# A change to a kernel

A Trainium2 kernel in raw Bass. Each change is traced through the code before it is run; then its result is given, and at the end why.

## The inputs

From the reference program:

~~~python
kernel_name = 'mk_adj_preln_d4_adj_512_a4b08d'
~~~

The reference program's inputs, by name, type and shape:

~~~text
x: float32 [2708, 512]
adj: float32 [2708, 2708]
L0_gnn_W: float32 [512, 512]
L0_gnn_a: float32 [1024, 1]
L0_gnn_wtrans: float32 [1024, 512]
L1_gnn_W: float32 [512, 512]
L1_gnn_a1: float32 [64, 8]
L1_gnn_a2: float32 [64, 8]
L1_gnn_a_ln: float32 [64]
L1_gnn_b_ln: float32 [64]
L2_gnn_W: float32 [512, 512]
L3_gnn_weight: float32 [512, 512]
L3_gnn_bias: float32 [512]
L3_gnn_node_w: float32 [512, 1]
L3_gnn_edge_w: float32 [512, 512]
~~~

## The kernel

This version passes the check below. Parts that the changes do not touch are left out, as marked.

~~~python
from contextlib import ExitStack
import concourse.bass as bass
from concourse import mybir
F32 = mybir.dt.float32
F16 = mybir.dt.float16
BF16 = mybir.dt.bfloat16
ALU = mybir.AluOpType
ACT = mybir.ActivationFunctionType
AXX = mybir.AxisListType.X
RMAX = bass.bass_isa.ReduceOp.max
RADD = bass.bass_isa.ReduceOp.add
P = 128
N = 2708
T = -(-N // P)
NP = T * P
LAST = N - (T - 1) * P
D = 512
KC = D // P
H = 8
DH = D // H
IB = T // 2
BW = 2 * P
BIG = 1e30
CLAMP = 1e28
WS = 64.0
# ... lines 26 to 28 left out
def free(t):
    return t + 1
def done(t):
    return t + 3
def ds(start, size):
    return bass.ds(start, size)
def wait_count(eng, sem, count, gate):
    eng.wait_ge(sem, count)
    eng.sem_inc(gate, 1)
class Kit:
    def __init__(self, nc, stack, prefix):
        self.nc, self.stack, self.prefix, self.semaphores = nc, stack, prefix, []
    def sb(self, name, shape, dt=F32, side=None):
        return self.stack.enter_context(self.nc.sbuf_tensor(f"{self.prefix}_{name}", [P] + list(shape), dt, side=side))
    def ps(self, name, shape, dt=F32):
        return self.stack.enter_context(self.nc.psum_tensor(f"{self.prefix}_{name}", [P] + list(shape), dt))
    def sems(self, names):
        made = [self.nc.alloc_semaphore(f"{self.prefix}_{n}") for n in names.split()]
        self.semaphores += made
        return made
# ... lines 49 to 51 left out
def flat(ap):
    return ap.rearrange("p o d -> p (o d)")
# ... lines 54 to 98 left out
    dve.tensor_scalar(w_hi[:], w[:], WS, None, ALU.mult).then_inc(s["w_hi"], 1)
    dve.wait_ge(s["w_hi"], 1)
    dve.scalar_tensor_tensor(w_lo[:], w[:], WS, w_hi[:], ALU.mult, ALU.subtract).then_inc(s["w_lo"], 1)
def split_product(pe, out, a_hi, a_lo, b_hi, b_lo, columns):
    for k in range(KC):
        pe.matmul(out, a_hi[:, k, :], b_hi[:, k, columns], start=(k == 0), stop=False, skip_group_check=True)
        pe.matmul(out, a_hi[:, k, :], b_lo[:, k, columns], start=False, stop=False, skip_group_check=True)
        last = pe.matmul(out, a_lo[:, k, :], b_hi[:, k, columns], start=False, stop=(k == KC - 1), skip_group_check=True)
    return last
# ... lines 108 to 179 left out
def answers(act, asked, answered, questions):
    for n, (out, function, of, scale) in enumerate(questions):
        act.wait_ge(asked, n + 1)
        act.activation(out, of, function, scale=scale).then_inc(answered, 1)
def setup(nc, dram, keep):
    with ExitStack() as stack:
        kit = Kit(nc, stack, "setup")
        (loaded, made) = kit.sems("loaded made")
# ... lines 188 to 201 left out
def prep0(nc, dram, keep):
    with ExitStack() as stack:
        kit = Kit(nc, stack, "p0")
        x_all, h = kit.sb("x_all", [T, D]), kit.sb("h", [2, D])
        hT_hi, hT_lo = kit.sb("hT_hi", [2, KC, P], F16), kit.sb("hT_lo", [2, KC, P], F16)
        w = kit.sb("w", [2, KC, D])
        w_hi, w_lo = kit.sb("w_hi", [2, KC, D], F16), kit.sb("w_lo", [2, KC, D], F16)
        wa = kit.sb("wa", [KC, 2])
        wa_hi, wa_lo = kit.sb("wa_hi", [KC, 2], F16), kit.sb("wa_lo", [KC, 2], F16)
        wo = kit.sb("wo", [2, 2, D], F16)
        wd_hi, wd_lo = kit.sb("wd_hi", [KC, 2 * H], F16), kit.sb("wd_lo", [KC, 2 * H], F16)
# ... lines 213 to 215 left out
        uvT = kit.sb("uvT", [P])
        tp = kit.ps("tp", [2, KC, P])
# ... lines 218 to 233 stand in the diff
        aln, bln = w[:, 1, 2, 0:DH], w[:, 1, 2, DH:2 * DH]
        wsum, wd = (w[:, 1, 3, n * P:n * P + KC * c].rearrange("p (k h) -> p k h", k=KC) for n, c in ((0, H), (1, 2 * H)))
        o_out = kit.sems("o_out0 o_out1")
        (w1_in, a12_in, ln_link, w1_hi_made, w1_lo_made, d_out) = kit.sems("w1_in a12_in ln_link w1_hi_made w1_lo_made d_out")
        x_t = tiles(dram["x0"])
# ... lines 239 to 245 stand in the diff
                    if c == 0:
                        sp.dma_start(wt[:], dram["w0t"].rearrange("(k p) n -> p k n", p=P)).then_inc(a_in, 16)
# ... lines 248 to 253 left out
                for n, name in enumerate(("a1", "a2")):
# ... lines 255 to 268 left out
                for i, part in enumerate((wd_hi, wd_lo)):
                    sp.dma_start(dram["w1s"][i].rearrange("p (k n) -> p k n", n=NX1)[:, :, D:NX1], part[:]).then_inc(d_out, 16)
                sp.wait_ge(uvt_copied, 1)
                sp.dma_start(dram["rows"][0:2 * T, :], uvT[0:2 * T, :]).then_inc(rows_out, 16)
                sp.wait_ge(rows_out, 16)
# ... lines 274 to 278 left out
            @block.scalar
            def _(act):
# ... lines 281 to 286 stand in the diff
                    act.wait_ge(tp_ready, done(t))
                    act.wait_ge(prod_done, free(t))
                    act.activation(hT_hi[:, b], tp[:, b], ACT.Copy).then_inc(hi_ready, 1)
                def finish(t, b):
                    act.wait_ge(prod_done, done(t))
                    act.activation(flat(z_hi[:, ds(t, 1), :]), main[:, b, :], ACT.Copy, scale=1 / WS).then_inc(z_hi_done, 1)
                def weights(c):
                    act.wait_ge(w_in[c], 16)
                    act.activation(w_hi[:, c], w[:, c], ACT.Copy, scale=WS).then_inc(w_hi_made, 1)
                def mask_rows(c):
                    act.wait_ge(piece_in[c], 16)
                    act.activation(am[:, c, :], a_rows[:, c, :], ACT.Copy, scale=BIG, bias=-BIG).then_inc(am_made, 1)
                def weights_1(k):
# ... lines 300 to 302 left out
                    act.activation(wo[:, k % 2, 0], w1[:, k], ACT.Copy, scale=WS).then_inc(w1_hi_made, 1)
                act.sem_inc(tp_ready, 2)
# ... lines 305 to 310 stand in the diff
                for m in range(KC):
                    for k in range(KC):
# ... lines 313 to 315 left out
                def transpose(t, b):
                    pe.wait_ge(h_ready, t + 1)
                    pe.wait_ge(lo_done, free(t))
                    for k in range(KC):
                        last = pe.transpose(tp[:, b, k, :], h[:, b, k * P:(k + 1) * P], keep["ident"][:])
                    last.then_inc(tp_ready, 1)
                def products(t, b):
                    pe.wait_ge(hi_ready, t + 1)
                    pe.wait_ge(lo_done, done(t))
                    pe.wait_ge(z_lo_done, free(t))
                    for half in range(2):
                        cols = slice(half * D, (half + 1) * D)
                        if isinstance(t, int) and t == 0:
                            pe.wait_ge(w_lo_made, half + 1)
                        split_product(pe, main[:, b, cols], hT_hi[:, b], hT_lo[:, b], w_hi[:, half], w_lo[:, half], slice(0, D))
                    if isinstance(t, int) and t == 0:
                        pe.wait_ge(wa_lo_made, 1)
                    pe.wait_ge(uv_done, done(t - 1))
# ... lines 334 to 351 stand in the diff
                    for b in range(2):
                        add(t + b, b)
            @block.vector
            def _(dve):
                def rest(c):
                    dve.wait_ge(w_hi_made, c + 1)
                    dve.scalar_tensor_tensor(w_lo[:, c], w[:, c], WS, w_hi[:, c], ALU.mult, ALU.subtract).then_inc(w_lo_made, 1)
                def weights_a():
# ... lines 360 to 362 left out
                    dve.tensor_scalar(wa_hi[:], wa[:], WS, None, ALU.mult).then_inc(wa_hi_made, 1)
                    dve.wait_ge(wa_hi_made, 1)
                    dve.scalar_tensor_tensor(wa_lo[:], wa[:], WS, wa_hi[:], ALU.mult, ALU.subtract).then_inc(wa_lo_made, 1)
# ... lines 366 to 386 left out
                def rest_1(k):
# ... lines 388 to 390 left out
                    dve.scalar_tensor_tensor(wo[:, k % 2, 1], w1[:, k], WS, wo[:, k % 2, 0], ALU.mult, ALU.subtract).then_inc(w1_lo_made, 1)
                def dots_split():
                    then(dve.tensor_scalar(wd_hi[:], wd, WS, None, ALU.mult))
                    dve.scalar_tensor_tensor(wd_lo[:], wd, WS, wd_hi[:], ALU.mult, ALU.subtract).then_inc(w1_lo_made, 1)
                def several(*acts):
                    return lambda: [act() for act in acts]
                def split(t, b):
                    dve.wait_ge(hi_ready, t + 1)
                    dve.tensor_tensor(hT_lo[:, b], tp[:, b], hT_hi[:, b], ALU.subtract).then_inc(lo_done, 1)
                def dots(t, b):
                    dve.wait_ge(prod_done, done(t))
                    dve.tensor_scalar(uv[:, :, ds(t, 1)], small[:, b, 0:2].unsqueeze(2), 1 / WS, None, ALU.mult).then_inc(uv_done, 1)
                def low(t, b):
                    dve.wait_ge(z_hi_done, t + 1)
                    dve.scalar_tensor_tensor(flat(z_lo[:, ds(t, 1), :]), main[:, b, :], 1 / WS, flat(z_hi[:, ds(t, 1), :]),
                                             ALU.mult, ALU.subtract).then_inc(z_lo_done, 1)
                here = lambda c: dve.wait_ge(x_in[c], 16)
                pipeline(dve, (0, dots), (2, split), (5, lambda t, b: moments(dve, t, b, x_all, stats, mv, std, s, gate)),
                         (4, lambda t, b: shift(dve, t, b, mv, std, rstd, nmr, h_ready, s, gate)), (0, low),
                         before=[(-3, lambda: rest(0)), (-1, lambda: rest(1)), (-1, weights_a), (2, bias_products), (4, several(lambda: centre(0), lambda: centre(1))),
# ... lines 411 to 418 stand in the diff
        kit = Kit(nc, stack, "m0")
        HJ, UNITS, HN = T // 2, IB * T, NP // 2
        RR, RS, RE, RM, RP = 2, 3, 2, 3, 5
        at32 = kit.sb("at32", [2, HJ, BW])
# ... lines 423 to 448 stand in the diff
        x_blocks = lambda name: dram[name].rearrange("(i q p) d -> i p q d", q=2, p=P)
        js = lambda half: slice(half * HJ, (half + 1) * HJ)
        with nc.Block() as block:
            @block.sync
            def _(sp):
# ... lines 454 to 457 left out
                    sp.dma_start(u_row[:, ib % 2, :], src.broadcast_to([P, BW])).then_inc(u_in[ib % 2], 16)
                def load_mask(ib, half):
# ... lines 460 to 466 stand in the diff
                def spread(ib):
                    sp.wait_ge(g_made, ib + 1)
                    sp.dma_start(dram["part2"][ib:ib + 1, :].rearrange("o (s q p) -> p (o s) q", s=2, p=P), g[:], allow_slow_non_contiguous=True).then_inc(g_out, 16)
# ... lines 470 to 479 left out
                    sp.wait_ge(x_made, ib + 1)
                    sp.dma_start(x_blocks("x1")[ib], x[:]).then_inc(x_out, 16)
# ... lines 482 to 489 stand in the diff
                        load_u(ib + 1)
                    load_x(max(ib - 1, 0)) if ib != 1 else None
# ... lines 492 to 502 left out
                sp.wait_ge(x_out, 16 * IB)
                for half in range(2):
# ... lines 505 to 520 stand in the diff
                                   scale=0.8).then_inc(r_made, 1)
                def exp(m):
                    j = m % T
# ... lines 524 to 526 left out
                    act.activation(e[:, m % RE, 0], sc[:, m % RS, 0], ACT.Exp, bias=keep["v02"][:, j:j + 1])
                    act.activation(e[:, m % RE, 1], sc[:, m % RS, 1], ACT.Exp, bias=negv[:, j:j + 1], scale=-1.0).then_inc(e_made, 1)
                def high(m):
                    act.wait_ge(pm_made, m + 1)
                    if m >= RP:
                        act.wait_ge(p_used, m - RP + 1)
                    act.activation(p_hi[:, m % RP], pm[:, m % RM], ACT.Copy).then_inc(hi_made, 1)
                def convert(m):
# ... lines 535 to 544 stand in the diff
                    n = 2 * ib + q
                    act.wait_ge(rden_made, ib + 1)
                    if ib > 0:
# ... lines 548 to 550 left out
                    act.activation(o[:, q], acc[:, n % 3, 1], ACT.Identity, scale=den[:, q, 1:2], bias=one[:, 0:1]).then_inc(o_made, 1)
# ... lines 552 to 560 left out
                def mask_rows(c):
# ... lines 562 to 564 left out
                    act.activation(am[:, c % 2, :], a_rows[:, c % 2, :], ACT.Copy, scale=BIG, bias=-BIG).then_inc(am_made, 1)
                act.sem_inc(am_made, 2)
                act.wait_ge(set_up, 1)
                act.wait_ge(v_made, 3)
# ... lines 569 to 597 left out
            def _(dve):
                def scores(m):
                    ib, j = divmod(m, T)
                    if m == 0:
                        dve.wait_ge(g_first, 1)
# ... lines 603 to 607 left out
                    dve.tensor_tensor(sc[:, m % RS], r[:, m % RR, :].unsqueeze(1).broadcast_to([P, 2, BW]), g_row[:, ib % 2],
                                      ALU.add).then_inc(sc_made, 1)
                def mask(m):
# ... lines 611 to 617 stand in the diff
                        dve.wait_ge(lo_made, m - RM + 1)
                    dve.scalar_tensor_tensor(pm[:, m % RM], e[:, m % RE], 1.0,
                                             at32[:, half, part, :].unsqueeze(1).broadcast_to([P, 2, BW]), ALU.min, ALU.mult).then_inc(pm_made, 1)
                def low(m):
# ... lines 622 to 628 stand in the diff
                        dve.wait_ge(o_made, 2 * ib)
                        dve.wait_ge(y_made, 2 * ib)
                    dve.scalar_tensor_tensor(den[:], iso[:, 2 * ib:2 * ib + 2].unsqueeze(2).broadcast_to([P, 2, 2]), float(N),
                                             rowsum[:, ib % 2, 0:4].rearrange("p (q s) -> p q s", s=2), ALU.mult, ALU.add).then_inc(den_made, 1)
                    dve.wait_ge(den_made, ib + 1)
                    dve.reciprocal(den[:], den[:]).then_inc(rden_made, 1)
                def evacuate(ib, q):
# ... lines 636 to 641 left out
                    dve.scalar_tensor_tensor(y[:, q], acc[:, n % 3, 0], den[:, q, 0:1], o[:, q], ALU.mult, ALU.subtract).then_inc(y_made, 1)
                def isolated(ib, q):
                    dve.wait_ge(y_made, 2 * ib + q + 1)
                    dve.scalar_tensor_tensor(y[:, q], cd[:], iso[:, 2 * ib + q:2 * ib + q + 1], y[:, q], ALU.mult, ALU.add).then_inc(iso_made, 1)
# ... lines 646 to 653 left out
                def extreme(c, least):
# ... lines 655 to 658 left out
                    if least:
                        dve.wait_ge(max_made, c + 1)
                        dve.tensor_tensor_reduce(am[:, c % 2, :], am[:, c % 2, :], vs, 1.0, -3e38, ALU.subtract, ALU.max,
# ... lines 662 to 669 left out
                def shifts(ib):
# ... lines 671 to 679 left out
                    of = slice(2 * ib, 2 * ib + 2)
                    u = uv[:, 0:1, of].broadcast_to([P, 2, 2])
                    then(dve.tensor_reduce(top[:], vx[:], AXX, ALU.max))
                    dve.tensor_scalar(iso[:, of], top[:, 0, :], -CLAMP, None, ALU.is_lt)
# ... lines 684 to 687 left out
                    then(dve.scalar_tensor_tensor(g[:], u, 0.2, g[:], ALU.mult, ALU.subtract))
                    then(dve.tensor_tensor(g[:], g[:], s2[:], ALU.mult))
                    dve.sem_inc(g_made, 1)
                dve.tensor_scalar(keep["v08"][:], uv[:, 1, :], 0.8, None, ALU.mult).then_inc(v_made, 1)
                dve.tensor_scalar(keep["v02"][:], uv[:, 1, :], 0.2, None, ALU.mult).then_inc(v_made, 1)
# ... lines 693 to 703 stand in the diff
                    dve.tensor_copy(wide, g[:].unsqueeze(3).broadcast_to([P, 2, 2, P])).then_inc(wide_made, 1)
                    dve.wait_ge(turned, 1)
                    dve.tensor_copy(g_row[:, 0].rearrange("p s i -> p (s i)"), acc[:, 2, 0]).then_inc(g_first, 1)
# ... lines 707 to 714 stand in the diff
                scores(1)
                for m in range(UNITS):
                    ib, j = divmod(m, T)
# ... lines 718 to 720 left out
                    if m > 0:
                        low(m - 1)
# ... lines 723 to 739 left out
                low(UNITS - 1)
# ... lines 741 to 746 left out
                finish(IB - 1)
            @block.tensor
# ... lines 749 to 756 stand in the diff
                        if n >= 3:
                            pe.wait_ge(y_made, n - 2)
                        if n == 2:
# ... lines 760 to 781 stand in the diff
                            pe.wait_ge(acc_made, n + 1)
# ... lines 783 to 794 stand in the diff
                order = []
                for ib in range(IB):
# ... lines 797 to 801 left out
def prep1(nc, dram, keep):
    with ExitStack() as stack:
        kit = Kit(nc, stack, "p1")
        x_all, h = kit.sb("x_all", [T, D]), kit.sb("h", [2, D])
        hT_hi, hT_lo = kit.sb("hT_hi", [2, KC, P], F16), kit.sb("hT_lo", [2, KC, P], F16)
        NX = D + 2 * H
        w_hi, w_lo = kit.sb("w_hi", [KC, NX], F16), kit.sb("w_lo", [KC, NX], F16)
# ... lines 809 to 812 left out
        ss, at = kit.sb("ss", [H, T]), kit.sb("at", [2 * H, T])
# ... lines 814 to 816 left out
        tp = kit.ps("tp", [2, KC, P])
        main = kit.ps("main", [2, D])
        small = kit.ps("small", [2, 256])
        r, f1, f2, d1, d2, nv = (keep[n] for n in ("r1", "f1", "f2", "d1", "d2", "nv"))
        x_in = kit.sems(" ".join(f"x_in{c}" for c in range(len(CHUNKS))))
        s = dict(zip("stats mv var std rstd nmr".split(), kit.sems("stats mv var std rstd nmr")))
        c_stored = kit.sems("c_stored0 c_stored1")
        (w_in, gate, v_in, link, h_ready, tp_ready, hi_ready, lo_done, prod_done, c_made, sq_made, ss_done,
         dots_done, sd_need, sd_made, g_made, g_all, e_need, e_made, up_ready, upt_made, upt_copied,
         rows_out) = kit.sems(
            "w_in gate v_in link h_ready tp_ready hi_ready lo_done prod_done c_made sq_made ss_done "
            "dots_done sd_need sd_made g_made g_all e_need e_made up_ready upt_made upt_copied rows_out")
        x_t = tiles(dram["x1"])
        with nc.Block() as block:
            @block.sync
            def _(sp):
                for ring in (lo_done, prod_done, c_made, sq_made, ss_done, dots_done):
                    sp.sem_inc(ring, 2)
                for stored in c_stored:
                    sp.sem_inc(stored, 16)
                for c, (t0, n) in enumerate(CHUNKS):
                    sp.dma_start(x_all[:, t0:t0 + n, :], x_t[:, t0:t0 + n, :]).then_inc(x_in[c], 16)
                    if c == 0:
                        for i, part in enumerate((w_hi, w_lo)):
                            sp.dma_start(part[:].rearrange("p k n -> p (k n)"), dram["w1s"][i]).then_inc(w_in, 16)
                        sp.dma_start(valid[:], dram["valid"]).then_inc(v_in, 16)
                def store(t, b):
                    sp.wait_ge(c_made, done(t))
# ... lines 845 to 956 left out
def attention1(nc, dram, keep):
    with ExitStack() as stack:
        kit = Kit(nc, stack, "m1")
        NB, NPAIR = len(BLOCKS), T // 2
        ALL = H * NB
        RB, RA, RU = 4, 3, 3
# ... lines 963 to 965 left out
        at = kit.sb("at", [IB, T, BW], F16)
# ... lines 967 to 975 left out
        lowp, both = kit.sb("lowp", [4, 2, YW]), kit.sb("both", [4, 2, YW])
# ... lines 977 to 979 left out
        acc = kit.ps("acc", [2, 4, 512])
        r, f1, f2, d1, d2, nv = (keep[n] for n in ("r1", "f1", "f2", "d1", "d2", "nv"))
        iso = keep["iso"]
        at_in, u_in, c_in, y_out = (kit.sems(n) for n in
# ... lines 984 to 995 left out
        def part(hf):
# ... lines 997 to 1005 left out
        with nc.Block() as block:
# ... lines 1007 to 1053 left out
            def _(act):
                def split(k, n, hf):
                    hi = y12[:, k % 2, part(hf), 0, 0, :] if n == 0 else y2[:, k % 2, part(hf), 0, :]
# ... lines 1057 to 1060 left out
                def low(g):
# ... lines 1062 to 1091 left out
            def _(dve):
                def make(g, p):
# ... lines 1094 to 1098 left out
                    to = pair(b01, (m // 2) % RB, nb)
# ... lines 1100 to 1155 left out
                def rest(k, n, hf):
                    of = part(hf)
                    hi, lo = (y12[:, k % 2, of, 0, 0, :], y12[:, k % 2, of, 1, 0, :]) if n == 0 else (y2[:, k % 2, of, 0, :], y2[:, k % 2, of, 1, :])
# ... lines 1159 to 1265 left out
            def _(pe):
                for g in range(ALL):
# ... lines 1268 to 1273 left out
                    for j in range(T):
# ... lines 1275 to 1278 left out
                        for q in range(2 * nb):
                            half = slice((q % 2) * P, (q % 2 + 1) * P)
                            full = acc_view(g, 2 * nb)[:, q]
                            pe.matmul(full.rearrange("p l y e -> p (l y e)"), pair(b01, (m // 2) % RB, nb)[:, m % 2, q // 2, half],
                                      y12[:, k % 2, j].rearrange("p l y e -> p (l y e)"), start=(j == 0), stop=False,
                                      skip_group_check=True)
# ... lines 1285 to 1290 left out
def prep2(nc, dram, keep):
    with ExitStack() as stack:
        kit = Kit(nc, stack, "p2")
        x_all, y_all, h = keep["x_all"], kit.sb("y_all", [T, D]), kit.sb("h", [2, D])
        hT_hi, hT_lo = kit.sb("hT_hi", [2, KC, P], F16), kit.sb("hT_lo", [2, KC, P], F16)
        w = kit.sb("w", [KC, D])
        w_hi, w_lo = kit.sb("w_hi", [KC, D], F16), kit.sb("w_lo", [KC, D], F16)
        stats, mv = kit.sb("stats", [T, 6]), kit.sb("mv", [T, 2])
        std, rstd, nmr = kit.sb("std", [T]), kit.sb("rstd", [T]), kit.sb("nmr", [T])
        sq, one = kit.sb("sq", [2, 2, D]), kit.sb("one", [1])
        ssq = kit.sb("ssq", [2, T])
        v = kit.sb("v", [10, T])
        tp = kit.ps("tp", [2, KC, P])
        main = kit.ps("main", [2, D])
# ... lines 1305 to 1318 left out
        both = lambda d: slice(2 * d, 2 * d + 2)
# ... lines 1320 to 1462 left out
                dve.tensor_scalar(w_hi[:], w[:], WS, None, ALU.mult).then_inc(s["w_hi"], 1)
                shift(0)
                dve.wait_ge(s["w_hi"], 1)
                dve.scalar_tensor_tensor(w_lo[:], w[:], WS, w_hi[:], ALU.mult, ALU.subtract).then_inc(s["w_lo"], 1)
# ... lines 1467 to 1561 left out
def midpoint2(nc, dram, keep):
    with ExitStack() as stack:
        kit = Kit(nc, stack, "m2")
        HJ = T // 2
        at = keep["at_first"]
        lowp, nom, rel = kit.sb("lowp", [2, D]), kit.sb("nom", [2, D]), keep["rel"]
        NX = 2 * D + 1
        w = kit.sb("w", [KC, NX])
        w_hi, w_lo = keep["w3_hi"], keep["w3_lo"]
        sq = kit.sb("sq", [2, 2, D])
        ss, sm, v = keep["ss"], keep["sm"], kit.sb("v", [10, T - 2])
        hi = kit.ps("hi", [2, D])
        lo = kit.ps("lo", [2, D])
        small = kit.ps("small", [2, 512])
        xs_hi, xs_lo, gcol, factor = keep["xs_hi"], keep["xs_lo"], keep["gcol"], keep["factor"]
        at_in = kit.sems("at_in0 at_in1")
# ... lines 1578 to 1670 left out
def prep3(nc, dram, keep):
    with ExitStack() as stack:
        kit = Kit(nc, stack, "p3")
        x_all, h, rel = keep["x_all"], kit.sb("h", [2, D]), keep["rel"]
        hT_hi, hT_lo = kit.sb("hT_hi", [2, KC, P], F16), kit.sb("hT_lo", [2, KC, P], F16)
        NX = 2 * D + 1
        w_hi, w_lo = keep["w3_hi"], keep["w3_lo"]
# ... lines 1678 to 1682 left out
        one = kit.sb("one", [4, 1])
        tp = kit.ps("tp", [2, KC, P])
        main = kit.ps("main", [2, D])
# ... lines 1686 to 1695 left out
        with nc.Block() as block:
# ... lines 1697 to 1712 left out
            def _(act):
# ... lines 1714 to 1726 left out
                def answer(n):
                    out, function, of, scale = factor_questions(ss, v)[n]
# ... lines 1729 to 1736 left out
            def _(pe):
# ... lines 1738 to 1743 left out
                def products(t, b):
# ... lines 1745 to 1748 left out
                    for m in range(KC):
                        of = slice(D + m * P, D + (m + 1) * P)
# ... lines 1751 to 1758 left out
            def _(dve):
# ... lines 1760 to 1772 left out
                def low(t, b):
# ... lines 1774 to 1797 left out
def attention3(nc, dram, keep):
    with ExitStack() as stack:
        kit = Kit(nc, stack, "m3")
        CW, SB, RL, RX = 512, 3, 3, 3
        low = nc.dram_tensor("low3", (T, P, (T - 1) * P), F32).ap()
# ... lines 1803 to 1808 left out
        a, at = kit.sb("a", [NP]), kit.sb("at", [T, P], F16)
        am, em = kit.sb("am", [2, T, P], BF16), kit.sb("em", [2, T, P])
        lw = kit.sb("lw", [RL, CW])
        w_hi, w_lo = kit.sb("w_hi", [NP], F16), kit.sb("w_lo", [NP], F16)
# ... lines 1813 to 1818 left out
        acc = kit.ps("acc", [2, D])
# ... lines 1820 to 1876 left out
        with nc.Block() as block:
# ... lines 1878 to 1937 left out
            def _(pe):
# ... lines 1939 to 1959 left out
                def sums(t):
                    pe.wait_ge(hil_made, t)
                    pe.wait_ge(lol_made, t)
                    r = rows(t)
                    for k in range(t):
                        pe.matmul(total[0:r], wT_hi[:, t % 2, k, 0:r], keep["ones16"][:, 0:1], start=(k == 0), stop=False,
                                  skip_group_check=True)
                        last = pe.matmul(total[0:r], wT_lo[:, t % 2, k, 0:r], keep["ones16"][:, 0:1], start=False, stop=(k == t - 1),
                                         skip_group_check=True)
                    last.then_inc(rsum_made, 1)
# ... lines 1970 to 2010 left out
            def _(dve):
# ... lines 2012 to 2040 left out
                def lower_max(t):
# ... lines 2042 to 2047 left out
                    of = {"em": em[:, t % 2], "mm": mm[:]}
# ... lines 2049 to 2079 left out
                def subtract(t):
# ... lines 2081 to 2130 left out
            def _(act):
# ... lines 2132 to 2143 left out
                def evacuate(t, c):
# ... lines 2145 to 2148 left out
                    if pieces(t, c):
                        lo, hi = beyond(t, c)
# ... lines 2151 to 2164 left out
                def exp_upper(t):
                    r, b, n0 = rows(t), t % 2, first(t)
                    act.wait_ge(nm_made, t + 1)
                    act.activation(emf[0:r, b, n0:N], emf[0:r, b, n0:N], ACT.Exp, bias=nm[0:r, b, :], accum_out=rs[0:r, b, :]).then_inc(expu_made, 1)
# ... lines 2169 to 2172 left out
                    act.activation(w_hi[0:r, n0:N], emf[0:r, b, n0:N], ACT.Copy).then_inc(hiu_made, 1)
                def exp_lower(t):
# ... lines 2175 to 2180 left out
                    act.activation(wT_hi[:, b, 0:t, 0:r], lower(t), ACT.Copy).then_inc(hil_made, 1)
                def move(t, g):
# ... lines 2183 to 2187 left out
                    act.activation(wT_hi[:, t % 2, j0:j0 + nj, 0:r], tw[:, 0, 0:nj, 0:r], ACT.Copy).then_inc(wt_hi, 1)
# ... lines 2189 to 2194 left out
                for t in range(T):
                    if t + 1 < T:
                        for c in range(len(EC[t + 1])):
                            evacuate(t + 1, c)
                            for g, at_c in enumerate(after_chunk(t)):
# ... lines 2200 to 2208 left out
def build(nc, dram):
    dram = dram | {"w1s": nc.dram_tensor("w1s", (2, P, KC * (D + 2 * H)), F16).ap()}
    with ExitStack() as stack:
        kit = Kit(nc, stack, "keep")
        keep = {"ident": kit.sb("ident", [P]), "ident16": kit.sb("ident16", [P], F16),
                "ones16": kit.sb("ones16", [P], F16), "iso": kit.sb("iso", [T]), "factor": kit.sb("factor", [T]),
                "ab": kit.sb("ab", [2 * H])}
        setup(nc, dram, keep)
# ... lines 2217 to 2223 stand in the diff
            attention0(nc, dram, keep)
        with ExitStack() as layer:
            kit = Kit(nc, layer, "keep1")
            keep |= {n: kit.sb(n, [H, T]) for n in ("r1", "f1", "f2", "d1", "d2", "nv")}
            prep1(nc, dram, keep)
            attention1(nc, dram, keep)
        with ExitStack() as right:
            kit_right = Kit(nc, right, "right")
            keep["x_all"] = kit_right.sb("x_all", [T, D], side="right")
            with ExitStack() as layer:
                kit = Kit(nc, layer, "keep2")
                keep |= {"xs_hi": kit.sb("xs_hi", [T, D], F16), "xs_lo": kit.sb("xs_lo", [T, D], F16), "gcol": kit.sb("gcol", [T, 3], F16),
                         "at_first": kit.sb("at_first", [2, T // 2, BW], F16)}
# ... lines 2237 to 2239 left out
                keep |= {n: kit_right.sb(n, [KC, 2 * D + 1], F16, side="right") for n in ("w3_hi", "w3_lo")}
# ... lines 2241 to 2243 left out
            keep |= {n: kit.sb(n, [T, D], F16) for n in ("s_hi", "s_lo")}
            keep |= {n: kit.sb(n, [KC, NP], F16) for n in ("e_hi", "e_lo")}
# ... lines 2246 to 2248 left out
def layouts(inputs):
# ... lines 2250 to 2253 left out
    x0[:N] = x
    rows = np.zeros((NP, NP), f32)
    rows[:N, :N] = adj
    adjT = np.ascontiguousarray(rows.reshape(IB, BW, T, P).transpose(0, 3, 2, 1))
    get = lambda name: np.ascontiguousarray(np.asarray(inputs[name]))
    valid = np.zeros((NP,), f32)
    valid[:N] = 1
# ... lines 2261 to 2279 left out
    dram = {name: nc.dram_tensor(name, a.shape, F32, kind="ExternalInput").ap() for name, a in arrays.items()}
    for name, shape in SCRATCH.items():
        dram[name] = nc.dram_tensor(name, shape, F16 if name == "at16" else F32).ap()
# ... lines 2283 to 2286 left out
~~~

## The check

Each version is built for the chip and then run in the instruction-level simulator with its race detector on. The run must end, and the outputs must be finite and agree with the reference within bounds. A version can fail by a data race, a semaphore race, a deadlock, NaN or inf, wrong values, a read of memory that it has not written, or a refusal by the build. The simulator fills memory that was never written with NaN and refuses most reads of bytes that still belong to an earlier tile.

## Change 1, to the kernel above

~~~diff
--- before.py
+++ after.py
@@ -218,16 +218,17 @@
         main = kit.ps("main", [2, 2 * D])
         small = kit.ps("small", [2, 256])
         NX1, CENTRED = D + 2 * H, (5, 7, 9, 11)
-        z_hi, z_lo, uv, zsum = keep["z_hi"], keep["z_lo"], keep["uv"], keep["zsum"]
+        z_hi, z_lo, uv, cd = keep["z_hi"], keep["z_lo"], keep["uv"], keep["cd"]
+        hsum, ones32 = kit.sb("hsum", [D]), kit.sb("ones32", [P])
         a_rows, am, HN = keep["a_rows"], keep["am"], NP // 2
         x_in = kit.sems(" ".join(f"x_in{c}" for c in range(len(CHUNKS))))
         s = dict(zip("stats mv var std rstd nmr".split(),
                      kit.sems("stats mv var std rstd nmr")))
         w_in, piece_in = kit.sems("w_in0 w_in1"), kit.sems("piece_in0 piece_in1")
         (w_hi_made, w_lo_made, wa_hi_made, wa_lo_made, am_made, gate, a_in, wa_made, wa_copied, h_ready, tp_ready, hi_ready, lo_done, prod_done, z_hi_done,
-         z_lo_done, uv_done, uvt_ready, uvt_copied, rows_out, zsum_made, zero_made) = kit.sems(
+         z_lo_done, uv_done, uvt_ready, uvt_copied, rows_out, hsum_made, zero_made, hs_ready, hs_hi, hs_lo, cs_ready, cd_made) = kit.sems(
             "w_hi_made w_lo_made wa_hi_made wa_lo_made am_made gate a_in wa_made wa_copied h_ready tp_ready hi_ready lo_done prod_done z_hi_done "
-            "z_lo_done uv_done uvt_ready uvt_copied rows_out zsum_made zero_made")
+            "z_lo_done uv_done uvt_ready uvt_copied rows_out hsum_made zero_made hs_ready hs_hi hs_lo cs_ready cd_made")
         w1 = wt
         a12, a12s, prod = (w[:, i // 2, 2 * (i % 2):2 * (i % 2) + 2].rearrange("p k (h e) -> p (k h) e", e=DH) for i in range(3))
         wprod = [w[:, 1, n, :].rearrange("p (h e) -> p h e", e=DH) for n in range(2)]
@@ -239,7 +240,7 @@
         with nc.Block() as block:
             @block.sync
             def _(sp):
-                for ring in (lo_done, prod_done, z_lo_done, uv_done):
+                for ring in (lo_done, prod_done, z_lo_done, uv_done, hsum_made):
                     sp.sem_inc(ring, 2)
                 for c, (t0, n) in enumerate(CHUNKS):
                     sp.dma_start(x_all[:, t0:t0 + n, :], x_t[:, t0:t0 + n, :]).then_inc(x_in[c], 16)
@@ -281,6 +282,7 @@
                 def normalise(t, b):
                     act.wait_ge(s["nmr"], t + 1)
                     act.wait_ge(tp_ready, free(t))
+                    act.wait_ge(hsum_made, free(t))
                     act.activation(h[:, b, :], flat(x_all[:, ds(t, 1), :]), ACT.Relu,
                                    bias=nmr[:, b:b + 1], scale=rstd[:, b:b + 1]).then_inc(h_ready, 1)
                 def high(t, b):
@@ -305,6 +307,9 @@
                 pipeline(act, (2, high), (4, lambda t, b: root(act, t, b, std, s)), (3, normalise), (0, finish),
                          before=[(-3, lambda: weights(0)), (-2, lambda: weights(1))] + [(10 + 2 * c, lambda c=c: mask_rows(c)) for c in range(2)]
                          + [(8, lambda: weights_1(0)), (10, lambda: weights_1(1)), (14, lambda: weights_1(2)), (16, lambda: weights_1(3))])
+                act.wait_ge(hs_ready, 1)
+                act.wait_ge(prod_done, done(T - 2))
+                act.activation(hT_hi[:, 0], tp[:, 1], ACT.Copy).then_inc(hs_hi, 1)
             @block.tensor
             def _(pe):
                 pe.wait_ge(a_in, 32)
@@ -334,18 +339,27 @@
                     last = split_product(pe, small[:, b, 0:2], hT_hi[:, b], hT_lo[:, b], wa_hi, wa_lo, slice(0, 2))
                     last.then_inc(prod_done, 1)
                 pipeline(pe, (2, transpose), (1, products))
+                pe.wait_ge(hsum_made, done(T - 1))
+                pe.wait_ge(lo_done, done(T - 1))
+                for k in range(KC):
+                    last = pe.matmul(tp[:, 1, k, :], hsum[:, k * P:(k + 1) * P], ones32[:], start=True, stop=True, skip_group_check=True)
+                last.then_inc(hs_ready, 1)
                 pe.wait_ge(uv_done, done(T - 1))
                 pe.transpose(tp[0:2 * T, 0, 0, :], uv[:].rearrange("p s t -> p (s t)"), keep["ident"][:]).then_inc(uvt_ready, 1)
+                pe.wait_ge(hs_lo, 1)
+                pe.wait_ge(z_lo_done, done(T - 2))
+                for half in range(2):
+                    last = split_product(pe, main[:, 0, half * D:(half + 1) * D], hT_hi[:, 0], hT_lo[:, 0], w_hi[:, half], w_lo[:, half], slice(0, D))
+                last.then_inc(cs_ready, 1)
             @block.gpsimd
             def _(pool):
-                pool.memset(zsum[:], 0.0).then_inc(zero_made, 1)
+                pool.memset(ones32[:], 1.0)
+                pool.memset(hsum[:], 0.0).then_inc(zero_made, 1)
                 pool.wait_ge(zero_made, 1)
                 def add(t, b):
-                    wait_count(pool, z_lo_done, done(t), gate)
-                    for n, part in enumerate((z_hi, z_lo)):
-                        if n == 1 or not isinstance(t, int) or t > 0:
-                            wait_count(pool, zsum_made, 2 * t + n, gate)
-                        pool.tensor_tensor(zsum[:], zsum[:], flat(part[:, ds(t, 1), :]), ALU.add).then_inc(zsum_made, 1)
+                    wait_count(pool, h_ready, t + 1, gate)
+                    wait_count(pool, hsum_made, t + 2, gate)
+                    pool.tensor_tensor(hsum[:], hsum[:], h[:, b, :], ALU.add).then_inc(hsum_made, 1)
                 add(0, 0)
                 add(1, 1)
                 with pool.Fori(2, T - 1, 2) as t:
@@ -411,8 +425,14 @@
                                  (6, several(lambda: centre(2), lambda: centre(3))), (8, lambda: dot_columns(0)),
                                  (10, several(lambda: dot_columns(1), lambda: rest_1(0))), (12, several(lambda: dot_columns(2), lambda: rest_1(1))),
                                  (14, lambda: dot_columns(3)), (17, lambda: rest_1(2)), (18, several(lambda: rest_1(3), dots_split))] + [(t0 - 6, lambda c=c: here(c)) for c, (t0, n) in enumerate(CHUNKS)])
+                dve.wait_ge(hs_hi, 1)
+                dve.tensor_tensor(hT_lo[:, 0], tp[:, 1], hT_hi[:, 0], ALU.subtract).then_inc(hs_lo, 1)
                 dve.wait_ge(uvt_ready, 1)
                 dve.tensor_copy(uvT[0:2 * T, :], tp[0:2 * T, 0, 0, :]).then_inc(uvt_copied, 1)
+                dve.wait_ge(cs_ready, 1)
+                dve.tensor_scalar(cd[:], main[:, 0, D:2 * D], 1.0 / (WS * N), None, ALU.mult).then_inc(cd_made, 1)
+                dve.wait_ge(cd_made, 1)
+                dve.scalar_tensor_tensor(cd[:], main[:, 0, 0:D], 1.0 / (WS * N), cd[:], ALU.mult, ALU.subtract).then_inc(cd_made, 1)
         kit.close()
 def attention0(nc, dram, keep):
     with ExitStack() as stack:
@@ -423,26 +443,27 @@
         at16 = kit.sb("at16", [2, HJ, BW], F16)
         u_row, v_row, g_row = kit.sb("u_row", [2, BW]), kit.sb("v_row", [NP]), kit.sb("g_row", [2, 2, BW])
         a_rows, am, dropped = keep["a_rows"], keep["am"], kit.sb("dropped", [HN], BF16)
-        ones32 = kit.sb("ones32", [P])
         vx, top, sign, one = kit.sb("vx", [2, 2, 2]), kit.sb("top", [2, 2]), kit.sb("sign", [2, 2]), kit.sb("one", [1])
         s1, s2, g = kit.sb("s1", [2, 2]), kit.sb("s2", [2, 2]), kit.sb("g", [2, 2])
-        negv, cd = kit.sb("negv", [T]), kit.sb("cd", [D])
+        negv, cd = kit.sb("negv", [T]), keep["cd"]
         r, sc, e, pm = kit.sb("r", [RR, BW]), kit.sb("sc", [RS, 2, BW]), kit.sb("e", [RE, 2, BW]), kit.sb("pm", [RM, 2, BW])
         p_hi, p_lo = kit.sb("p_hi", [RP, 2, BW], F16), kit.sb("p_lo", [RP, 2, BW], F16)
+        ones_packed = kit.sb("ones_packed", [1], F16)
+        COPIES = (0, 32, 64)
         y, o, x = kit.sb("y", [2, D]), kit.sb("o", [2, D]), kit.sb("x", [2, D])
         den = kit.sb("den", [2, 2])
         acc = kit.ps("acc", [3, 2, D])
         rowsum = kit.ps("rowsum", [2, 512])
-        z_hi, z_lo, zsum = keep["z_hi"], keep["z_lo"], keep["zsum"]
+        z_hi, z_lo = keep["z_hi"], keep["z_lo"]
         ones, iso, uv = keep["ones16"], keep["iso"], keep["uv"]
         u_in, g_in, piece_in = kit.sems("u_in0 u_in1"), kit.sems("g_in0 g_in1"), kit.sems("piece_in0 piece_in1")
         at_in, at16_ready, at16_out = (kit.sems(f"{n}0 {n}1") for n in ("at_in", "at16_ready", "at16_out"))
         (rows_in, x_in, x_out, g_out, set_up, v_made, r_made, sc_made, e_made, pm_made, hi_made, lo_made, p_used, acc_made,
          den_made, rden_made, o_made, y_made, iso_made, elu_made, plus_made, x_made, am_made, max_made, min_made, ext_link,
-         g_made, cd_made, zs_made, ones_made, wide_made, turned, g_first) = kit.sems(
+         g_made, wide_made, turned, g_first, blank_made, v_packed, z_packed, ones_made) = kit.sems(
             "rows_in x_in x_out g_out set_up v_made r_made sc_made e_made pm_made hi_made lo_made p_used acc_made "
             "den_made rden_made o_made y_made iso_made elu_made plus_made x_made am_made max_made min_made ext_link "
-            "g_made cd_made zs_made ones_made wide_made turned g_first")
+            "g_made wide_made turned g_first blank_made v_packed z_packed ones_made")
         DEN_AT, EVACUATE_AT, ISO_AT, PLUS_AT, FINISH_AT = 1, (2, 4), (15, 16), 18, 20
         O_AT, ELU_AT = (1, 3), 17
         MASK_AT, EXTREME_AT, SHIFTS_AT = (1, 3, 6, 9), (3, 5, 6, 8, 9, 10, 12, 13), 14
@@ -460,7 +481,12 @@
                     if ib > 0:
                         sp.wait_ge(pm_made, (ib - 1) * T + (half + 1) * HJ)
                         sp.wait_ge(at16_ready[half], ib)
-                    sp.dma_start(at32[:, half], dram["adjT"][ib, :, js(half), :]).then_inc(at_in[half], 16)
+                    if half == 0:
+                        sp.dma_start(at32[:, 0], dram["adjT"][ib, :, js(0), :]).then_inc(at_in[0], 16)
+                    else:
+                        sp.dma_start(at32[:, 1, 0:HJ - 1], dram["adjT"][ib, :, HJ:T - 1, :]).then_inc(at_in[1], 16)
+                        for r0 in COPIES:
+                            sp.dma_start(at32[r0:r0 + LAST, 1, HJ - 1], dram["adjT"][ib, 0:LAST, T - 1, :]).then_inc(at_in[1], 16)
                 def store_mask(ib, half):
                     sp.wait_ge(at16_ready[half], ib + 1)
                     sp.dma_start(dram["at16"][ib, :, js(half), :], at16[:, half]).then_inc(at16_out[half], 16)
@@ -482,8 +508,16 @@
                 v = dram["rows"][T:2 * T, :].rearrange("(o t) p -> o (t p)", o=1)
                 sp.dma_start(v_row[:], v.broadcast_to([P, NP])).then_inc(rows_in, 16)
                 load_u(0)
+                sp.wait_ge(rows_in, 16)
                 load_mask(0, 0)
+                sp.wait_ge(blank_made, 1)
                 load_mask(0, 1)
+                sp.wait_ge(v_made, 3)
+                for r0 in COPIES[1:]:
+                    for of in (keep["v08"], keep["v02"], negv):
+                        sp.dma_start(of[r0:r0 + LAST, T - 1:T], of[0:LAST, T - 1:T], allow_slow_non_contiguous=True).then_inc(v_packed, 16)
+                for r0, part in zip(COPIES[1:], (z_lo, z_hi)):
+                    sp.dma_start(z_hi[r0:r0 + LAST, T - 1, :], part[0:LAST, T - 1, :]).then_inc(z_packed, 16)
                 for ib in range(IB):
                     more = ib + 1 < IB
                     if more:
@@ -505,16 +539,23 @@
                     sp.wait_ge(at16_out[half], 16 * IB)
             @block.gpsimd
             def _(pool):
-                pool.memset(ones32[:], 1.0).then_inc(ones_made, 1)
                 pool.memset(sign[:, 0, :], 1.0)
                 pool.memset(sign[:, 1, :], -1.0)
                 pool.memset(one[:], 1.0).then_inc(set_up, 1)
+                pool.wait_ge(set_up, 1)
+                for n, (r0, r1, value) in enumerate(((0, 32, 1.0), (32, 64, 0.0), (64, P, 1.0))):
+                    pool.memset(ones_packed[r0:r1, :], value).then_inc(ones_made, 1)
+                    pool.wait_ge(ones_made, n + 1)
+                pool.memset(at16[:, 1, HJ - 1], 0.0)
+                pool.memset(at32[:, 1, HJ - 1], 0.0).then_inc(blank_made, 1)
             @block.scalar
             def _(act):
                 def relu(m):
                     ib, j = divmod(m, T)
                     if j == 0:
                         act.wait_ge(u_in[ib % 2], 16 * (ib // 2 + 1))
+                    if m == T - 1:
+                        act.wait_ge(v_packed, 96)
                     if m >= RR:
                         act.wait_ge(sc_made, m - RR + 1)
                     act.activation(r[:, m % RR, :], u_row[:, ib % 2, :], ACT.Relu, bias=keep["v08"][:, j:j + 1],
@@ -535,10 +576,13 @@
                     ib, j = divmod(m, T)
                     half, part = divmod(j, HJ)
                     if part == 0:
-                        act.wait_ge(at_in[half], 16 * (ib + 1))
+                        act.wait_ge(at_in[half], (16, 64)[half] * (ib + 1))
                         if ib > 0:
                             act.wait_ge(at16_out[half], 16 * ib)
-                    last = act.activation(at16[:, half, part], at32[:, half, part], ACT.Copy)
+                    if j == T - 1:
+                        act.wait_ge(blank_made, 1)
+                    r = slice(0, P if j < T - 1 else 32)
+                    last = act.activation(at16[r, half, part], at32[r, half, part], ACT.Copy)
                     if part == HJ - 1:
                         last.then_inc(at16_ready[half], 1)
                 def minus(ib, q):
@@ -611,7 +655,7 @@
                     ib, j = divmod(m, T)
                     half, part = divmod(j, HJ)
                     if part == 0:
-                        dve.wait_ge(at_in[half], 16 * (ib + 1))
+                        dve.wait_ge(at_in[half], (16, 64)[half] * (ib + 1))
                     dve.wait_ge(e_made, m + 1)
                     if m >= RM:
                         dve.wait_ge(hi_made, m - RM + 1)
@@ -622,7 +666,11 @@
                     dve.wait_ge(hi_made, m + 1)
                     if m >= RP:
                         dve.wait_ge(p_used, m - RP + 1)
-                    dve.tensor_tensor(p_lo[:, m % RP], pm[:, m % RM], p_hi[:, m % RP], ALU.subtract).then_inc(lo_made, 1)
+                    if m % T < T - 1:
+                        dve.tensor_tensor(p_lo[:, m % RP], pm[:, m % RM], p_hi[:, m % RP], ALU.subtract).then_inc(lo_made, 1)
+                    else:
+                        low = p_hi[COPIES[2]:P, m % RP]
+                        dve.tensor_tensor(low, pm[COPIES[2]:P, m % RM], low, ALU.subtract).then_inc(lo_made, 1)
                 def denominator(ib):
                     dve.wait_ge(acc_made, 2 * ib + 1)
                     if ib > 0:
@@ -693,11 +741,6 @@
                 dve.tensor_scalar(negv[:], uv[:, 1, :], -0.2, None, ALU.mult).then_inc(v_made, 1)
                 dve.wait_ge(rows_in, 16)
                 dve.wait_ge(set_up, 1)
-                def column_means():
-                    dve.wait_ge(zs_made, 1)
-                    dve.tensor_scalar(cd[:], acc[:, 2, 1], 1.0 / N, None, ALU.mult).then_inc(cd_made, 1)
-                    dve.wait_ge(cd_made, 1)
-                    dve.scalar_tensor_tensor(cd[:], acc[:, 2, 0], 1.0 / N, cd[:], ALU.mult, ALU.subtract).then_inc(cd_made, 1)
                 def spread_first():
                     wide = o[:, 0, :].rearrange("p (s q c) -> p s q c", s=2, q=2)
                     dve.wait_ge(ext_link, 6)
@@ -707,8 +750,6 @@
                 for c in range(4):
                     for least in (False, True):
                         extreme(c, least)
-                    if c == 1:
-                        column_means()
                 shifts(0)
                 spread_first()
                 scores(0)
@@ -749,8 +790,8 @@
             def _(pe):
                 def sums(ib, j, q, s, lo):
                     part = (p_hi, p_lo)[lo][:, (ib * T + j) % RP, s, q * P:(q + 1) * P]
-                    return pe.matmul(rowsum[:, ib % 2, 2 * q + s:2 * q + s + 1], part, ones[:, 0:1],
-                                     start=(j == 0 and q == 0 and s == 0 and lo == 0), stop=(j == T - 1 and lo == 1), skip_group_check=True)
+                    return pe.matmul(rowsum[:, ib % 2, 2 * q + s:2 * q + s + 1], part, (ones if j < T - 1 else ones_packed)[:, 0:1],
+                                     start=(j == 0 and q == 0 and s == 0 and lo == 0), stop=(j == T - 1), skip_group_check=True)
                 def products(ib, j, q):
                     m, n = ib * T + j, 2 * ib + q
                     if j == 0:
@@ -760,22 +801,24 @@
                             pe.wait_ge(g_first, 1)
                         if ib >= 2 and q == 0:
                             pe.wait_ge(rden_made, ib - 1)
+                    if m == T - 1:
+                        pe.wait_ge(z_packed, 32)
+                        pe.wait_ge(ones_made, 3)
                     pe.wait_ge(lo_made, m + 1)
                     for s in range(2):
                         to = acc[:, n % 3, s]
                         hi, lo = (part[:, m % RP, s, q * P:(q + 1) * P] for part in (p_hi, p_lo))
                         of = slice(s * D, (s + 1) * D)
-                        pe.matmul(to, hi, z_hi[:, j, of], start=(j == 0), stop=False, skip_group_check=True)
-                        last = pe.matmul(to, hi, z_lo[:, j, of], start=False, stop=False, skip_group_check=True)
-                        if not (j == T - 1 and q == 1):
-                            sums(ib, j, q, s, 0)
-                        last = pe.matmul(to, lo, z_hi[:, j, of], start=False, stop=(j == T - 1), skip_group_check=True)
-                        if not (j == T - 1 and q == 1):
-                            last = sums(ib, j, q, s, 1)
+                        last = pe.matmul(to, hi, z_hi[:, j, of], start=(j == 0), stop=(j == T - 1), skip_group_check=True)
+                        if j == T - 1:
+                            continue
+                        pe.matmul(to, hi, z_lo[:, j, of], start=False, stop=False, skip_group_check=True)
+                        sums(ib, j, q, s, 0)
+                        pe.matmul(to, lo, z_hi[:, j, of], start=False, stop=False, skip_group_check=True)
+                        last = sums(ib, j, q, s, 1)
                     if j == T - 1 and q == 0:
-                        for s in range(2):
-                            for half in range(2):
-                                last = sums(ib, j, 1, s, half)
+                        for qs in range(4):
+                            last = sums(ib, j, qs // 2, qs % 2, 0)
                     if j == T - 1:
                         last.then_inc(acc_made, 1)
                         if q == 1:
@@ -783,12 +826,7 @@
                             pe.sem_inc(p_used, 1)
                     elif q == 1:
                         last.then_inc(p_used, 1)
-                pe.wait_ge(ones_made, 1)
-                for s in range(2):
-                    last = pe.matmul(acc[:, 2, s], ones32[:], zsum[:, s * D:(s + 1) * D], start=True, stop=True, skip_group_check=True)
-                last.then_inc(zs_made, 1)
                 pe.wait_ge(wide_made, 1)
-                pe.wait_ge(cd_made, 2)
                 for i in range(4):
                     last = pe.transpose(acc[:, 2, 0, i * P:(i + 1) * P], o[:, 0, i * P:(i + 1) * P], keep["ident"][:])
                 last.then_inc(turned, 1)
@@ -2217,7 +2255,7 @@
         with ExitStack() as layer:
             kit = Kit(nc, layer, "keep0")
             keep |= {"z_hi": kit.sb("z_hi", [T, 2 * D], F16), "z_lo": kit.sb("z_lo", [T, 2 * D], F16),
-                     "uv": kit.sb("uv", [2, T]), "zsum": kit.sb("zsum", [2 * D]),
+                     "uv": kit.sb("uv", [2, T]), "cd": kit.sb("cd", [D]),
                      "a_rows": kit.sb("a_rows", [2, NP // 2]), "am": kit.sb("am", [2, NP // 2], BF16),
                      "v08": kit.sb("v08", [T]), "v02": kit.sb("v02", [T])}
             prep0(nc, dram, keep)
~~~

### Trace

1. The hunks in order.
- prep0: `zsum` gives way to `cd` (keep0). `hsum` [512] and `ones32` [128] are added, with semaphores `hsum_made`, `hs_ready`, `hs_hi`, `hs_lo`, `cs_ready`, `cd_made`.
- sp: `hsum_made` gets +2. act: `normalise` waits on it, and a tail copies `tp[:, 1]` to `hT_hi[:, 0]`.
- pe tail: a ones product into `tp[:, 1]`, later a split product into `main[:, 0]`.
- pool: memsets, and adds of `h`. dve tail: `hT_lo[:, 0]`, then `cd`.
- attention0: `ones_packed`; `at32` last tile loaded three times at partitions 0, 32 and 64; SBUF copies of `v08`, `v02`, `negv`, `z_hi`; `at_in[1]` steps by 64; `low` is in place at T-1; `sums` and `products` are shortened at T-1; `column_means` is removed.

2. Constants. N=2708 gives T=22, LAST=20, HJ=11, IB=11, NP=2816. Copies lie at rows 0–19, 32–51 and 64–83, with no overlap.

3. Ring `hsum_made`. It starts at +2. `add(0)` waits `t + 2` = 2, `add(1)` waits 3, and `add(21)` waits 23, which is 2 plus 21 earlier adds. `normalise(t)` waits `free(t)` = t+1: t=2 waits 3, so `add(0)` has read `h[:, 0]`; t=21 waits 22, so `add(19)` is done. `Fori(2, T - 1, 2)` runs 2..20 with b=0,1, reaching 21. Can sp's +2 be confused with pool's +1? Pool's first increment needs 2 already there, so no.

4. `ones32` has no increment of its own. It precedes `pool.memset(hsum[:], 0.0).then_inc(zero_made, 1)` on the pool queue. The Trainium skill's GPSIMD page says consecutive Pool instructions are no barrier between Q7 cores, but each core works its own 16 partitions in FIFO order, and completion needs all eight. So completion of the second memset puts the first behind every core, and `hsum_made` ≥ 24 follows from that. PE's read is ordered.

5. The ones product. `pe.wait_ge(lo_done, done(T - 1))` = 24 means all 22 splits have read `tp`, and each split followed its `hi_ready`. `tp[:, 1]` is 2 KiB, one bank. With `lhsT = hsum[:, k*P...]` and `rhs = ones32`, out[m, n] is the sum over partitions of feature kP+m, the same for every n: exactly a transposed h whose rows are all the column sum. Four `start=True` matmuls write disjoint columns and none accumulates afterwards.

6. Act tail: it waits `hs_ready`, and `prod_done` ≥ `done(T - 2)` = 23, the products through tile 20, whose b is 0. `hT_hi[:, 0]` is free of PE; the dve reader, split(20), is behind `lo_done`. `hT_lo[:, 0]` is written by dve after `hs_hi`, which carries the same ordering. Meanwhile PE may transpose into `tp[.., 0, 0, :]`, the other bank.

7. Could the second product hit `main[:, 0]` while it is still read? `z_lo_done` ≥ 23 covers low(20), which followed `z_hi_done`. `main[:, 1]`, perhaps still read, lies in other banks. `w_hi` and `w_lo` are fp16 tensors of their own; the reused scratch is `w`. Rows of `main[:, 0]` become WS times the sum of z. dve forms second half/(WS·N), waits `cd_made`, then first half/(WS·N) minus it, the sign of the removed code. One operand is PSUM, the other SBUF. |h| of a normalised row is at most about 22.6, so the sum stays below about 61,000, inside fp16. Circular wait? pe → `hs_ready` → act → `hs_hi` → dve → `hs_lo` → pe, and the intervening `uv_done` comes from the finished dve pipeline. No cycle.

8. Space in prep0, in bytes. keep 1264. keep0: z 90112, uv 176, cd 2048, a_rows 11264, am 5632, v08/v02 176, giving 109408. prep0 printed: x_all 45056, h 4096, hT 4096, w 16384, w_hi/lo 16384, wa 64, wo 4096, wd 256, uvT 512, hsum and ones32 2560, giving 93504. Total 204176. The declaration of `wt` and the statistics are left out; a [KC, D] `wt` would make 212368 against about 208 KiB. The net growth is 512 bytes, from `zsum` 4096 to `cd` 2048 plus 2560. The total cannot be closed from the printed lines; nothing printed exceeds the limit. attention0 shrinks.

9. Mask load. `at32[:, 1, 0:HJ - 1]` takes adjT 11:21, ten tiles; the three copies take `0:LAST` of tile 21. That is 4×16=64 per trip, and both waits use `(16, 64)[half] * (ib + 1)`. For ib=1, half 1, sp first waits `pm_made` ≥ 22 and `at16_ready[1]` ≥ 1, both after consumers waited for 64, so increments of two trips do not mix. Rows 20–31, 52–63 and 84–127 come from pool's memset; `sp.wait_ge(blank_made, 1)` precedes the first load, and dve inherits that through `at_in`. `at16` rows 32–127 are zero; act waits `blank_made`, and the store follows `at16_ready`.

10. Copies of v. `v_made` ≥ 3, then six DMAs: 96, matching `act.wait_ge(v_packed, 96)` in `relu(21)`. exp(21) follows on act through r_made and sc_made. Earlier units read columns below 21, other bytes. `z_packed` 2×16=32, waited by PE at m=21 on both q; unit 43 is later on the same queue. Source and destination partitions are disjoint.

11. Packed arithmetic. `high(21)` writes all of `p_hi`; dve, after `hi_made`, overwrites rows 64–127 with pm − hi. Both inputs start at partition 64, and the aliasing is elementwise at one address. PE waits `lo_made`; act's reuse of the slot waits `p_used`. Rows give hi·z_hi, hi·z_lo and lo·z_hi; other rows of pm are zero and their z is finite. `ones_packed` 1/0/1 counts hi and lo once; `ones_made` 3 is waited. Is `p_lo`'s slot read unwritten at T-1? `continue` comes before every use.

12. Sums order. At j=0, q=0, s=0 the start flag clears the rowsum bank; nothing else starts there. At T-1, q=0 all four columns are closed before `acc_made`, and `denominator` waits `2 * ib + 1`. For q=1 `last` is the s=1 product.

13. Removed waits. `cd_made` and `zs_made` protected `acc[:, 2]` against the old mean; that writer is gone, and `n == 2` still waits `g_first`. `cd` is now finished in the earlier block. Local names `r` and `low` shadow only inside their functions. Unpacking counts match the strings.

14. No printed line yields a fault. The riskiest new access is PE's packed read of `z_hi` and `p_hi` at m=21, closed by `pe.wait_ge(z_packed, 32)` and `lo_made`. The residual risk is prep0's space, with `wt` unseen. The forecast is a pass.

Verdict before the run: it passes the check (chance of passing: 77 in 100).

### Result

The version passed the check. It also gave the right result on a Trainium2 chip.

## Why change 1 passed

A near version failed with a data race:

~~~text
RaceCondition: Serialization hazard (Pool instruction with Q7 core 2 writing SBUF partitions 32-47 then Pool instruction with Q7 core 0 writing SBUF partitions 32-47): the earlier instruction is Pool instruction #33 and engine Pool is only synchronized with Pool instructions through #30 when the current instruction issues; two Q7 cores both reading, or both writing, the same 16 SBUF partitions at the same time can corrupt data and hang the Pool engine (seen on trn2 hardware). Make the Pool engine wait for the earlier instruction's completion before it issues the current one.
Earlier instruction:
[cut]
~~~

From that version to this one:

~~~diff
--- before.py
+++ after.py
@@ -461,8 +461,8 @@
         (rows_in, x_in, x_out, g_out, set_up, v_made, r_made, sc_made, e_made, pm_made, hi_made, lo_made, p_used, acc_made,
          den_made, rden_made, o_made, y_made, iso_made, elu_made, plus_made, x_made, am_made, max_made, min_made, ext_link,
-         g_made, wide_made, turned, g_first, blank_made, v_packed, z_packed) = kit.sems(
+         g_made, wide_made, turned, g_first, blank_made, v_packed, z_packed, ones_made) = kit.sems(
             "rows_in x_in x_out g_out set_up v_made r_made sc_made e_made pm_made hi_made lo_made p_used acc_made "
             "den_made rden_made o_made y_made iso_made elu_made plus_made x_made am_made max_made min_made ext_link "
-            "g_made wide_made turned g_first blank_made v_packed z_packed")
+            "g_made wide_made turned g_first blank_made v_packed z_packed ones_made")
         DEN_AT, EVACUATE_AT, ISO_AT, PLUS_AT, FINISH_AT = 1, (2, 4), (15, 16), 18, 20
         O_AT, ELU_AT = (1, 3), 17
@@ -543,6 +543,8 @@
                 pool.memset(sign[:, 1, :], -1.0)
                 pool.memset(one[:], 1.0).then_inc(set_up, 1)
-                for r0, r1, value in ((0, 32, 1.0), (32, 64, 0.0), (64, P, 1.0)):
-                    pool.memset(ones_packed[r0:r1, :], value)
+                pool.wait_ge(set_up, 1)
+                for n, (r0, r1, value) in enumerate(((0, 32, 1.0), (32, 64, 0.0), (64, P, 1.0))):
+                    pool.memset(ones_packed[r0:r1, :], value).then_inc(ones_made, 1)
+                    pool.wait_ge(ones_made, n + 1)
                 pool.memset(at16[:, 1, HJ - 1], 0.0)
                 pool.memset(at32[:, 1, HJ - 1], 0.0).then_inc(blank_made, 1)
@@ -802,5 +804,5 @@
                     if m == T - 1:
                         pe.wait_ge(z_packed, 32)
-                        pe.wait_ge(blank_made, 1)
+                        pe.wait_ge(ones_made, 3)
                     pe.wait_ge(lo_made, m + 1)
                     for s in range(2):
~~~

The easiest place to break was the new set of Pool memsets on `ones_packed`. A Pool compute instruction counts its Q7 cores from the operand's start partition. A full-height memset therefore has core 2 writing partitions 32–47, while `pool.memset(ones_packed[r0:r1, :], value)` with r0 = 32 has core 0 writing them.

The near version's message names exactly those writers, core 2 then core 0 on 32–47, with Pool synchronized only through #30 and the earlier instruction being #33. The rule is the message's: Pool must wait for the earlier instruction's completion. The GPSIMD page agrees that consecutive Pool instructions are no barrier between cores.

The message does not name the pair by code. The earlier one is likely `pool.memset(one[:], 1.0)`; the `ones_packed[0:32]` memset uses only cores 0 and 1. `pool.wait_ge(set_up, 1)` now orders the full-height memsets before the partial ones. `pool.wait_ge(ones_made, n + 1)` orders each partial one before the next memset. The last such wait matters too: core 0 writes 64–79 in the third slice, and core 4 writes them in `pool.memset(at16[:, 1, HJ - 1], 0.0)`. That second collision is not run by itself.

The version passed the simulator and, separately, gave the right result on the chip.

The trace in hindsight. The forecast was right. The step that should have decided it is missing: step 11 only says "`ones_made` 3 is waited", which is PE's read, and never compares the start partitions of the Pool memsets. Step 4 cites the Pool core rule, but only for `ones32` and `hsum`, both full-height, where the cores coincide. The riskiest access named in step 14 was the packed `z_hi` read, not these writes.

Step 8 left its total open because `wt` is not printed; the build's acceptance settles that space fits. Step 12 rests partly on the left-out `order` of products, which puts the earlier q = 1 sums before the close; the pass settles that on the runs made.

To carry over. When a change adds Pool memsets over partition slices, count the Q7 cores from each operand's start partition. Where neighbouring Pool instructions put different cores on the same 16 partitions, look for a Pool wait on the earlier one's completion.
